# Regrouping the low-half weight computation between VectorE and GpSimd during attention weight preparation

A Trainium2 kernel in raw Bass, reviewed for correctness before it was run.

## The reference

~~~python
import numpy as np
import jax
import jax.numpy as jnp
def _softmax(x, axis=-1):
    return jax.nn.softmax(x, axis=axis)
def _gelu(x):
    return jax.nn.gelu(x, approximate=True)
def _silu(x):
    return jax.nn.silu(x)
def _sigmoid(x):
    return jax.nn.sigmoid(x)
def _layernorm(x, axis=-1, eps=1e-05):
    m = jnp.mean(x, axis=axis, keepdims=True)
    v = jnp.var(x, axis=axis, keepdims=True)
    return (x - m) / jnp.sqrt(v + eps)
def _scatter_add(tgt, idx, src, axis=0):
    return tgt.at[idx].add(src)
def _segment_sum(src, seg, n):
    return jax.ops.segment_sum(src, seg, n)
kernel_name = 'mk_sandwich_d2_jaxref_r8_0720e9'
def setup_inputs(seed: int=0):
    np.random.seed(seed)
    _w = jnp.asarray
    def _L0_attn_setup():
        import jax, jax.numpy as jnp
        import numpy as np
        D_MODEL = 256
        N_HEADS = 16
        D_K = 128
        EPS = 1e-05
        ROPE_BASE = 10000.0
        def rope(x):
            b, s, h, d = x.shape
            d2 = d // 2
            theta = 1.0 / ROPE_BASE ** (jnp.arange(0, d, 2, dtype=jnp.float32) / d)
            pos = jnp.arange(s, dtype=jnp.float32)
            freqs = pos[:, None] * theta[None, :]
            freqs = jnp.concatenate([freqs, freqs], axis=-1)
            cos = jnp.cos(freqs)[None, :, None, :]
            sin = jnp.sin(freqs)[None, :, None, :]
            x_rot = jnp.concatenate([-x[..., d2:], x[..., :d2]], axis=-1)
            return x * cos + x_rot * sin
        key = jax.random.key(seed)
        ks = jax.random.split(key, 10)
        hd = N_HEADS * D_K
        def xavier(k, shape):
            fan_in, fan_out = (shape[1], shape[0])
            lim = np.sqrt(6.0 / (fan_in + fan_out))
            return jax.random.uniform(k, shape, jnp.float32, -lim, lim)
        return {'h': jax.random.normal(ks[0], (2, 256, D_MODEL), jnp.float32), 'wq': xavier(ks[1], (hd, D_MODEL)), 'bq': jnp.zeros((hd,), jnp.float32), 'wk': xavier(ks[2], (hd, D_MODEL)), 'bk': jnp.zeros((hd,), jnp.float32), 'wv': xavier(ks[3], (hd, D_MODEL)), 'bv': jnp.zeros((hd,), jnp.float32), 'wo': xavier(ks[4], (D_MODEL, hd)), 'bo': jnp.zeros((D_MODEL,), jnp.float32), 'ln_g': jnp.ones((D_MODEL,), jnp.float32), 'ln_b': jnp.zeros((D_MODEL,), jnp.float32)}
    _L0_attn_in = _L0_attn_setup()
    def _L0_ffn_setup():
        import jax, jax.numpy as jnp
        import numpy as np
        BLOCK_SIZE = 32
        HIDDEN_SIZE = 256
        MLP_DIM = 2048
        NVFP4_LUT = jnp.array([0.0, 0.5, 1.0, 1.5, 2.0, 3.0, 4.0, 6.0, 0.0, -0.5, -1.0, -1.5, -2.0, -3.0, -4.0, -6.0], dtype=jnp.float32)
        def dequant_nvfp4(W_packed, scales, block=BLOCK_SIZE):
            N = W_packed.shape[0]
            low = W_packed & 15
            high = W_packed >> 4 & 15
            idx = jnp.stack([low, high], axis=-1).reshape(N, -1)
            vals = NVFP4_LUT[idx]
            K = vals.shape[1]
            vals = vals.reshape(N, K // block, block) * scales[:, :, None]
            return vals.reshape(N, K)
        key = jax.random.key(seed)
        ks = jax.random.split(key, 7)
        x = jax.random.normal(ks[0], (4, 32, HIDDEN_SIZE), dtype=jnp.float32)
        gate_W_packed = jax.random.randint(ks[1], (MLP_DIM, HIDDEN_SIZE // 2), 0, 32, dtype=jnp.int32)
        gate_scales = jax.random.uniform(ks[2], (MLP_DIM, HIDDEN_SIZE // BLOCK_SIZE), dtype=jnp.float32) * 0.1 + 0.001
        up_W_packed = jax.random.randint(ks[3], (MLP_DIM, HIDDEN_SIZE // 2), 0, 32, dtype=jnp.int32)
        up_scales = jax.random.uniform(ks[4], (MLP_DIM, HIDDEN_SIZE // BLOCK_SIZE), dtype=jnp.float32) * 0.1 + 0.001
        down_W_packed = jax.random.randint(ks[5], (HIDDEN_SIZE, MLP_DIM // 2), 0, 32, dtype=jnp.int32)
        down_scales = jax.random.uniform(ks[6], (HIDDEN_SIZE, MLP_DIM // BLOCK_SIZE), dtype=jnp.float32) * 0.1 + 0.001
        return {'x': x, 'gate_W_packed': gate_W_packed, 'gate_scales': gate_scales, 'up_W_packed': up_W_packed, 'up_scales': up_scales, 'down_W_packed': down_W_packed, 'down_scales': down_scales}
    _L0_ffn_in = _L0_ffn_setup()
    def _L1_attn_setup():
        import jax, jax.numpy as jnp
        import numpy as np
        B, L, D, H = (4, 512, 256, 16)
        HD = D // H
        EPS = 1e-09
        def phi(x):
            return jax.nn.elu(x) + 1.0
        key = jax.random.key(seed)
        k1, k2, k3 = jax.random.split(key, 3)
        x = jax.random.normal(k1, (B, L, D), dtype=jnp.float32)
        W_qkv = jax.random.normal(k2, (3 * D, D), dtype=jnp.float32) * D ** (-0.5)
        W_out = jax.random.normal(k3, (D, D), dtype=jnp.float32) * D ** (-0.5)
        return {'x': x, 'W_qkv': W_qkv, 'W_out': W_out}
    _L1_attn_in = _L1_attn_setup()
    def _L1_ffn_setup():
        import jax, jax.numpy as jnp
        import numpy as np
        HIDDEN = 256
        INTER = 688
        LUT_SIZE = 16
        def _ghost_linear(x, idx, lut):
            w = lut[idx]
            return jnp.einsum('bsh,oh->bso', x, w)
        key = jax.random.key(seed)
        k_x, k_lut, k_g, k_u, k_d = jax.random.split(key, 5)
        x = jax.random.normal(k_x, (2, 512, HIDDEN), dtype=jnp.float32)
        lut = jax.random.normal(k_lut, (LUT_SIZE,), dtype=jnp.float32) * 0.02
        gate_idx = jax.random.randint(k_g, (INTER, HIDDEN), 0, LUT_SIZE, dtype=jnp.int32)
        up_idx = jax.random.randint(k_u, (INTER, HIDDEN), 0, LUT_SIZE, dtype=jnp.int32)
        down_idx = jax.random.randint(k_d, (HIDDEN, INTER), 0, LUT_SIZE, dtype=jnp.int32)
        return {'x': x, 'lut': lut, 'gate_idx': gate_idx, 'up_idx': up_idx, 'down_idx': down_idx}
    _L1_ffn_in = _L1_ffn_setup()
    _d = {'L0_attn_h': _L0_attn_in['h'], 'L0_attn_wq': _L0_attn_in['wq'], 'L0_attn_bq': _L0_attn_in['bq'], 'L0_attn_wk': _L0_attn_in['wk'], 'L0_attn_bk': _L0_attn_in['bk'], 'L0_attn_wv': _L0_attn_in['wv'], 'L0_attn_bv': _L0_attn_in['bv'], 'L0_attn_wo': _L0_attn_in['wo'], 'L0_attn_bo': _L0_attn_in['bo'], 'L0_attn_ln_g': _L0_attn_in['ln_g'], 'L0_attn_ln_b': _L0_attn_in['ln_b'], 'L0_ffn_gate_W_packed': _L0_ffn_in['gate_W_packed'], 'L0_ffn_gate_scales': _L0_ffn_in['gate_scales'], 'L0_ffn_up_W_packed': _L0_ffn_in['up_W_packed'], 'L0_ffn_up_scales': _L0_ffn_in['up_scales'], 'L0_ffn_down_W_packed': _L0_ffn_in['down_W_packed'], 'L0_ffn_down_scales': _L0_ffn_in['down_scales'], 'L1_attn_W_qkv': _L1_attn_in['W_qkv'], 'L1_attn_W_out': _L1_attn_in['W_out'], 'L1_ffn_lut': _L1_ffn_in['lut'], 'L1_ffn_gate_idx': _L1_ffn_in['gate_idx'], 'L1_ffn_up_idx': _L1_ffn_in['up_idx'], 'L1_ffn_down_idx': _L1_ffn_in['down_idx']}
    _x0 = _d['L0_attn_h']
    _d['L0_attn_h'] = jax.random.normal(jax.random.fold_in(jax.random.key(seed), 1), (2, 512, 256), dtype=_x0.dtype)
    del _x0
    return _d
def reference(L0_attn_h, L0_attn_wq, L0_attn_bq, L0_attn_wk, L0_attn_bk, L0_attn_wv, L0_attn_bv, L0_attn_wo, L0_attn_bo, L0_attn_ln_g, L0_attn_ln_b, L0_ffn_gate_W_packed, L0_ffn_gate_scales, L0_ffn_up_W_packed, L0_ffn_up_scales, L0_ffn_down_W_packed, L0_ffn_down_scales, L1_attn_W_qkv, L1_attn_W_out, L1_ffn_lut, L1_ffn_gate_idx, L1_ffn_up_idx, L1_ffn_down_idx):
    def _L0_attn_ref(h, wq, bq, wk, bk, wv, bv, wo, bo, ln_g, ln_b):
        import jax, jax.numpy as jnp
        import numpy as np
        D_MODEL = 256
        N_HEADS = 16
        D_K = 128
        EPS = 1e-05
        ROPE_BASE = 10000.0
        def rope(x):
            b, s, h, d = x.shape
            d2 = d // 2
            theta = 1.0 / ROPE_BASE ** (jnp.arange(0, d, 2, dtype=jnp.float32) / d)
            pos = jnp.arange(s, dtype=jnp.float32)
            freqs = pos[:, None] * theta[None, :]
            freqs = jnp.concatenate([freqs, freqs], axis=-1)
            cos = jnp.cos(freqs)[None, :, None, :]
            sin = jnp.sin(freqs)[None, :, None, :]
            x_rot = jnp.concatenate([-x[..., d2:], x[..., :d2]], axis=-1)
            return x * cos + x_rot * sin
        residual = h
        mu = jnp.mean(h, axis=-1, keepdims=True)
        var = jnp.mean(jnp.square(h - mu), axis=-1, keepdims=True)
        x = (h - mu) * jax.lax.rsqrt(var + EPS) * ln_g + ln_b
        b, s, _ = x.shape
        q = (x @ wq.T + bq).reshape(b, s, N_HEADS, D_K)
        k = (x @ wk.T + bk).reshape(b, s, N_HEADS, D_K)
        v = (x @ wv.T + bv).reshape(b, s, N_HEADS, D_K)
        q = rope(q)
        k = rope(k)
        scale = 1.0 / np.sqrt(D_K)
        attn = jnp.einsum('bihd,bjhd->bhij', q, k) * scale
        causal = jnp.triu(jnp.ones((s, s), dtype=bool), k=1)
        attn = jnp.where(causal[None, None], -jnp.inf, attn)
        attn = jax.nn.softmax(attn, axis=-1)
        o = jnp.einsum('bhij,bjhd->bihd', attn, v).reshape(b, s, N_HEADS * D_K)
        return o @ wo.T + bo + residual
    def _L0_ffn_ref(x, gate_W_packed, gate_scales, up_W_packed, up_scales, down_W_packed, down_scales):
        import jax, jax.numpy as jnp
        import numpy as np
        BLOCK_SIZE = 32
        HIDDEN_SIZE = 256
        MLP_DIM = 2048
        NVFP4_LUT = jnp.array([0.0, 0.5, 1.0, 1.5, 2.0, 3.0, 4.0, 6.0, 0.0, -0.5, -1.0, -1.5, -2.0, -3.0, -4.0, -6.0], dtype=jnp.float32)
        def dequant_nvfp4(W_packed, scales, block=BLOCK_SIZE):
            N = W_packed.shape[0]
            low = W_packed & 15
            high = W_packed >> 4 & 15
            idx = jnp.stack([low, high], axis=-1).reshape(N, -1)
            vals = NVFP4_LUT[idx]
            K = vals.shape[1]
            vals = vals.reshape(N, K // block, block) * scales[:, :, None]
            return vals.reshape(N, K)
        B, S, H = x.shape
        xt = x.reshape(B * S, H)
        Wg = dequant_nvfp4(gate_W_packed, gate_scales)
        Wu = dequant_nvfp4(up_W_packed, up_scales)
        Wd = dequant_nvfp4(down_W_packed, down_scales)
        gate = jnp.einsum('th,nh->tn', xt, Wg)
        up = jnp.einsum('th,nh->tn', xt, Wu)
        gelu = jnp.tanh(0.7978845608028654 * (gate + 0.044715 * gate ** 3)) * gate * 0.5 + gate * 0.5
        inter = gelu * up
        out = jnp.einsum('tn,hn->th', inter, Wd)
        return out.reshape(B, S, H)
    def _L1_attn_ref(x, W_qkv, W_out):
        import jax, jax.numpy as jnp
        import numpy as np
        B, L, D, H = (4, 512, 256, 16)
        HD = D // H
        EPS = 1e-09
        def phi(x):
            return jax.nn.elu(x) + 1.0
        b, l, d = x.shape
        qkv = x @ W_qkv.T
        q, k, v = jnp.split(qkv, 3, axis=-1)
        q = q.reshape(b, l, H, HD).transpose(0, 2, 1, 3)
        k = k.reshape(b, l, H, HD).transpose(0, 2, 1, 3)
        v = v.reshape(b, l, H, HD).transpose(0, 2, 1, 3)
        q = phi(q)
        k = phi(k)
        kv_cumsum = jnp.cumsum(k * v, axis=2)
        k_cumsum = jnp.cumsum(k, axis=2)
        out = q * kv_cumsum / (q * k_cumsum + EPS)
        out = out.transpose(0, 2, 1, 3).reshape(b, l, d)
        return out @ W_out.T * HD ** (-0.5)
    def _L1_ffn_ref(x, lut, gate_idx, up_idx, down_idx):
        import jax, jax.numpy as jnp
        import numpy as np
        HIDDEN = 256
        INTER = 688
        LUT_SIZE = 16
        def _ghost_linear(x, idx, lut):
            w = lut[idx]
            return jnp.einsum('bsh,oh->bso', x, w)
        gate = _ghost_linear(x, gate_idx, lut)
        up = _ghost_linear(x, up_idx, lut)
        h = jax.nn.silu(gate) * up
        return _ghost_linear(h, down_idx, lut)
    x = L0_attn_h
    x = x + _layernorm(_L0_attn_ref(_layernorm(x, axis=-1), L0_attn_wq, L0_attn_bq, L0_attn_wk, L0_attn_bk, L0_attn_wv, L0_attn_bv, L0_attn_wo, L0_attn_bo, L0_attn_ln_g, L0_attn_ln_b), axis=-1)
    x = x + _layernorm(_L0_ffn_ref(_layernorm(x, axis=-1), L0_ffn_gate_W_packed, L0_ffn_gate_scales, L0_ffn_up_W_packed, L0_ffn_up_scales, L0_ffn_down_W_packed, L0_ffn_down_scales), axis=-1)
    x = x + _layernorm(_L1_attn_ref(_layernorm(x, axis=-1), L1_attn_W_qkv, L1_attn_W_out), axis=-1)
    x = x + _layernorm(_L1_ffn_ref(_layernorm(x, axis=-1), L1_ffn_lut, L1_ffn_gate_idx, L1_ffn_up_idx, L1_ffn_down_idx), axis=-1)
    return x
_drawn_inputs = setup_inputs
def setup_inputs(seed=0):
    import zlib
    import numpy as np
    out = dict(_drawn_inputs(seed))
    spreads = {'L0_attn_bq': (0.0, 0.8),
     'L0_attn_bk': (0.0, 0.8),
     'L0_attn_bv': (0.0, 0.1),
     'L0_attn_bo': (0.0, 0.1),
     'L0_attn_ln_g': (1.0, 0.6),
     'L0_attn_ln_b': (0.0, 0.1)}
    factors = {'L0_attn_wq': 4.982, 'L0_attn_wk': 4.585}
    for name, (base, spread) in spreads.items():
        noise = np.random.default_rng([zlib.crc32(name.encode()), seed]).standard_normal(out[name].shape)
        drawn = base * np.exp(spread * noise) if base else spread * noise
        out[name] = jnp.asarray(drawn.astype(out[name].dtype))
    for name, factor in factors.items():
        out[name] = (out[name] * factor).astype(out[name].dtype)
    return out
~~~

## The kernel before

This version passed the check below.

Parts that the change does not touch are left out, as marked.

~~~python
from contextlib import ExitStack
import concourse.bass as bass
from concourse import mybir
ALU = mybir.AluOpType
ACT = mybir.ActivationFunctionType
AX_X = mybir.AxisListType.X
F32 = mybir.dt.float32
F16 = mybir.dt.float16
BF16 = mybir.dt.bfloat16
FP8 = mybir.dt.float8e4
I32 = mybir.dt.int32
U16 = mybir.dt.uint16
U8 = mybir.dt.uint8
P = 128
B, S, D = 2, 512, 256
TPB = S // P
KC = D // P
HEADS, DK = 16, 128
HD = HEADS * DK
LN_EPS = 1e-5
MASKED = -1e30
X_SCALE = 16.0
W_SCALE = 256.0
P_SCALE = 64.0
UNITS = B * HEADS
TRI = TPB * (TPB + 1) // 2
W_COLS = 1024
W_PIECES = HEADS + 2
LOWS_AT = {-2: (1,), **{s: (s + 3,) for s in range(-1, HEADS - 1)}}
POOL_COLS = 3 * D
RESIDUAL_STEPS = {10: 0, 12: 1}
X0_NORM_AT = {2: (1, "nrm"), 7: (0, "xa"), 9: (1, "xa")}
BYTES_AT = tuple(range(UNITS - 6, UNITS - 2))
X0_TURN_AT = {4: 0, 5: 1}
MLP = 2048
M_TILES = MLP // P
NIBBLES = 2
Q_BLOCK = 32
Q_ROWS = Q_BLOCK // NIBBLES
Q_COLS = 512
Q_PIECES = 3 * MLP // Q_COLS
FP4_AS_FP8 = 64.0
DW = 1024
FT = D // P
ATT_SCALE = 16.0
CUM_EPS = 1e-9
OUT1_SCALE = (D // 16) ** -0.5
FFN_SCALE = 1 / W_SCALE
ATT1_SCALE = OUT1_SCALE / (ATT_SCALE * W_SCALE)
INTER = 688
I_TILES = -(-INTER // P)
LUT = 16
GU_COLS = KC * 2 * INTER
DOWN_COLS = I_TILES * D
HALF = P // 2
CHUNKS = tuple((c, min(512, GU_COLS - c)) for c in range(0, GU_COLS, 512)) + tuple(
    (GU_COLS + c, 512) for c in range(0, DOWN_COLS, 512))
PAIRS = len(CHUNKS)
LOOKUPS = 2 * PAIRS
HIT_AT = {12: 0, 13: 1, 14: 2, 15: 3, 16: 4, 18: 5, 20: 6, 25: 7, 28: 8}
LOOKED_UP_AT = {14: 0, 15: 1, 16: 2, 17: 3, 18: 4, 19: 5, 24: 6, 31: 7, 32: 8}
CODES_AT = {9: 0, 11: 1, 13: 2, 14: 3, 15: 4, 16: 5, 19: 6, 21: 7, 26: 8}
GATE_PAIRS = -(-GU_COLS // 512)
UNIT = S // 2
A_UNITS = 2 * B
ROWS_OF = ((0, TPB), (TPB, 2 * TPB), (TPB, TPB + 2), (TPB + 2, 2 * TPB))
# ... lines 67 to 69 left out
EVENTS = ((0, 0, "y"), (0, 0, "x"), (0, 1, "y"), (0, 1, "x"), (1, 0, "y"), (1, 0, "x"), (1, 2, "y"), (1, 2, "x"),
          (2, 0, "y"), (2, 0, "x"), (1, 3, "y"), (1, 3, "x"), (2, 2, "y"), (2, 2, "x"), (2, 3, "y"), (2, 3, "x"),
          (3, 0, "y"), (3, 2, "y"), (3, 3, "y"))
SHIFTED = tuple(e for e in EVENTS if e[:2] in ((0, 0), (0, 1), (1, 0), (1, 2), (2, 0), (2, 2)))
COPIED = ((0, 0), (0, 1), (3, 0))
SUMS = ((0, 0), (0, 1), (1, 3), (3, 0), (2, 3), (3, 2), (3, 3))
ADDS = ((0, 1), (1, 0), (1, 2), (2, 0), (1, 3), (2, 2), (2, 3), (3, 0), (3, 2), (3, 3))
TURNS = ((0, 0), (0, 1), (1, 0), (1, 1))
HALF_TURNS = ((2, 0), (2, 1), (2, 2), (3, 0), (3, 1), (2, 3), (3, 2), (3, 3))
def sandwich(nc, x_in, per_head, bqT, bkT, bvT, bo, gT, bT, ropes, w1T, packed, scales, codes, lut, out):
    with ExitStack() as ctx:
        def sb(name, shape, dt):
            return ctx.enter_context(nc.sbuf_tensor(name, shape, dt))
        def sem(name):
            return ctx.enter_context(nc.semaphore(name))
        bank = [ctx.enter_context(nc.psum_tensor(f"bank{i}", [P, 512], F32)) for i in range(8)]
# ... lines 86 to 247 left out
        a_wh = sem("a_wh")
        d_wl = sem("d_wl")
        t_proj = sem("t_proj")
        t_v = sem("t_v")
# ... lines 252 to 256 left out
        a_qkh = sem("a_qkh")
        a_vh = sem("a_vh")
        a_oh = sem("a_oh")
        d_max = sem("d_max")
        d_rope = sem("d_rope")
        d_pl = sem("d_pl")
        d_vl = sem("d_vl")
        a_rinv = sem("a_rinv")
        d_rinv = sem("d_rinv")
        d_ol = sem("d_ol")
        d_acc = sem("d_acc")
        d_x = sem("d_x")
        d_x0 = sem("d_x0")
        g_rot = sem("g_rot")
        g_qkl = sem("g_qkl")
        x_tok = x_in.rearrange("b (t p) d -> p (b t) d", p=P)
        out_tok = out.rearrange("b (t p) d -> p (b t) d", p=P)
        w1_dram = w1T.rearrange("(c p) n -> p c n", p=P)
        def w_high(j):
            return w_all_h[:, j, :] if j < HEADS else w1h[:, j - HEADS, :]
        def w_low(j):
            return w_all_l[:, j, :] if j < HEADS else w1l[:, j - HEADS, :]
        def of_head(h, w, c=0):
            o = w * D + c * DK
            n = D if w == 3 else DK
            return [a[:, h, o:o + n] for a in (w_all_h, w_all_l)]
        def lows_before(j):
            return min(j, HEADS), max(j - 1, 0)
        def q_piece(j):
            c0 = j // 3 * Q_COLS
            return j % 3, slice(c0, c0 + Q_COLS)
        def lookup(s):
            c0, n = CHUNKS[s // 2]
            rows = slice(s % 2 * HALF, (s % 2 + 1) * HALF)
            if c0 < GU_COLS:
                return c0, n, rows, wh[3][rows, c0:c0 + n], wl[3][rows, c0:c0 + n]
            return c0, n, rows, w2dh[rows, c0 - GU_COLS:c0 - GU_COLS + n], w2dl[rows, c0 - GU_COLS:c0 - GU_COLS + n]
        def unpack_beside(m):
            j = 3 * (m // 4 + 1) + m % 4
            return j if m % 4 < 3 and j < Q_PIECES else None
        def event(phase, part, what):
            return EVENTS.index((phase, part, what))
        def rows_of(part):
            return range(*ROWS_OF[part])
        def row_slice(part):
            return slice(*ROWS_OF[part])
        def y_halves(phase, part):
            passes = [e[:2] for e in SHIFTED if e[2] == "y"]
            return sum(len(rows_of(q)) // 2 for _, q in passes[:passes.index((phase, part))])
        def x_pass(phase, part):
            return [e[:2] for e in SHIFTED if e[2] == "x"].index((phase, part))
        def turn_bank(phase, b, c):
            return (proj_bank, S_bank[0])[c] if (phase, b) == (1, 0) else side_bank[c]
        def half_bank(phase, u):
            return side_bank[{(2, 1): 1, (3, 1): 1, (2, 3): 1}.get((phase, u), 0)]
        def half_turn(phase, u):
            return B * len(TURNS) + HALF_TURNS.index((phase, u))
# ... lines 314 to 317 left out
        def tokens(u):
            return slice(u * UNIT, (u + 1) * UNIT)
        def pieces_of(n):
            if RUN2 <= n < RUN3:
# ... lines 322 to 330 left out
        STEPS = range(-2, UNITS + 2)
# ... lines 332 to 336 left out
        def _(sp):
            def load_x(b):
                sp.dma_start(x[:, b * TPB:(b + 1) * TPB, :], x_tok[:, b * TPB:(b + 1) * TPB, :]).then_inc(s_x[b], 16)
            def load_w(j):
                if j >= 4:
                    by_dve, by_pool = lows_before(j - 3)
                    if by_pool:
                        sp.wait_ge(g_wl, by_pool)
                    sp.wait_ge(d_wl, by_dve)
                src = per_head[j] if j < HEADS else w1_dram[:, j - HEADS, :]
                sp.dma_start(stage[:, j % 4, :], src).then_inc(s_w[j % 4], 16)
            def load_fp4(j):
                w, cols = q_piece(j)
                if j >= 4:
                    sp.wait_ge(g_w32, NIBBLES * (j - 3))
                sp.dma_start(raw[:, j % 4, :], packed[w, :, cols]).then_inc(s_raw[j % 4], 16)
                sp.dma_start(scl[:, j % 4, :], scales[w, :, cols]).then_inc(s_raw[j % 4], 16)
            def turn(u):
                b, h, p = head(u)
# ... lines 356 to 367 left out
            for s in STEPS:
# ... lines 369 to 375 left out
                if s == HEADS + 4:
                    sp.dma_start(lut_row[:, :], lut.partition_broadcast(P)).then_inc(s_lut, 16)
                    by_dve, by_pool = lows_before(W_PIECES)
                    sp.wait_ge(d_wl, by_dve)
                    sp.wait_ge(g_wl, by_pool)
                    for j in range(4):
                        load_fp4(j)
# ... lines 383 to 388 left out
                c0, n, rows, _, _ = lookup(s)
                for h in range(2):
                    sp.dma_start(idx[h * HALF:(h + 1) * HALF, s % 4, 0:n], codes[rows, c0:c0 + n]).then_inc(s_idx[s % 4], 16)
            for part in (0, 2, 3):
                rows = row_slice(part)
                sp.wait_ge(d_x, ADDS.index((3, part)) + 1)
                sp.dma_start(out_tok[:, rows, :], x[:, rows, :]).then_inc(s_out, 16)
            sp.wait_ge(s_out, 16 * 3)
        @block.gpsimd
        def _(pool):
            pool.memset(identf[:, :], 0.0).then_inc(g_const, 1)
            pool.memset(identb[:, :], 0.0).then_inc(g_const, 1)
            pool.memset(maskb[:, :], 0.0).then_inc(g_const, 1)
            pool.memset(eps_ln[:, :], LN_EPS).then_inc(g_const, 1)
            pool.memset(minus_half[:, :], -0.5).then_inc(g_const, 1)
            pool.memset(zerob[:, :], 0.0).then_inc(g_const, 1)
            pool.memset(eps_twice[:, :], LN_EPS ** 2).then_inc(g_const, 1)
            pool.wait_ge(g_const, 7)
            for m in (identf, identb):
                pool.affine_select(out=m[:, :], in_=m[:, :], compare_op=ALU.not_equal, fill=1.0, base=0,
                                   pattern=[[-1, P]], channel_multiplier=1).then_inc(g_ident, 1)
            pool.affine_select(out=maskb[:, :], in_=maskb[:, :], compare_op=ALU.is_ge, fill=MASKED, base=0,
                               pattern=[[-1, P]], channel_multiplier=1).then_inc(g_ident, 1)
            pool.wait_ge(g_ident, 3)
            pool.tensor_tensor(twice[:, :], identf[:, 0:HALF], identf[:, HALF:P], ALU.add).then_inc(g_twice, 1)
            def low_w(j):
                pool.wait_ge(a_wh, j + 1)
                n = POOL_COLS if j < HEADS else W_COLS
                pool.tensor_tensor(w_low(j)[:, 0:n], stage[:, j % 4, 0:n], w_high(j)[:, 0:n], ALU.subtract).then_inc(g_wl, 1)
            def residual(b):
                pool.wait_ge(s_bo, 16)
                pool.wait_ge(a_xa, b + 1)
                for t in range(b * TPB, (b + 1) * TPB):
                    last = pool.tensor_tensor(xa[:, t, :], xa[:, t, :], bo_row[:, :], ALU.add)
                last.then_inc(g_res, 1)
            def rotate(u):
                b, h, p = head(u)
                low, high = slice(0, HALF), slice(HALF, P)
                cos_a, sin_a, cos_b, sin_b = (turned[:, p, i, :] for i in range(4))
                pool.wait_ge(d_rope, 2 * u + 2)
                if u:
                    pool.wait_ge(g_qkl, 2 * u)
                pieces = [j for k in range(-2, u - 1) for j in LOWS_AT.get(k, ())]
                pool.wait_ge(g_wl, len(pieces))
                if u - 2 in RESIDUAL_STEPS:
                    pool.wait_ge(g_res, RESIDUAL_STEPS[u - 2] + 1)
                for w, part in enumerate((low, high)):
                    pool.tensor_tensor(rr[low, w, :], cos_a[part], sin_b[part], ALU.subtract)
                    pool.tensor_tensor(rr[high, w, :], cos_b[part], sin_a[part], ALU.add).then_inc(g_rot, 1)
            def low_qk(u):
                b, h, p = head(u)
                pool.wait_ge(g_rot, 2 * u + 2)
                for w in range(2):
                    pool.wait_ge(a_qkh, 2 * u + w + 1)
                    pool.tensor_tensor(qkl[:, p, w, :], rr[:, w, :], qkh[:, p, w, :], ALU.subtract).then_inc(g_qkl, 1)
            def step(s):
                if there(s + 1):
                    rotate(s + 1)
                    low_qk(s + 1)
                for j in LOWS_AT.get(s, ()):
                    low_w(j)
                if s in RESIDUAL_STEPS:
                    residual(RESIDUAL_STEPS[s])
            def scaled(j):
                pool.wait_ge(d_bits, 2 * j + 2)
                if j >= 2:
                    pool.wait_ge(d_fl, NIBBLES * (j - 1))
                for c in range(NIBBLES):
                    code = bits[j % 2][:, c, :].bitcast(FP8)
                    pool.tensor_tensor(w32[j % 2][:, c, :], code, scl[:, j % 4, :], ALU.mult).then_inc(g_w32, 1)
            def low_inter(n, rows=P):
                pool.wait_ge(a_ih, n + 1)
                pool.tensor_tensor(il[n % 2][0:rows, :], inter[0:rows, n % 2, :], ih[n % 2][0:rows, :],
                                   ALU.subtract).then_inc(g_il, 1)
            def weights_of(u):
                rows = phi[u % 2][:, 1, :]
                pool.wait_ge(d_ksum, u + 1)
                pool.wait_ge(d_phi, 2 * u + 2)
                if u:
                    pool.wait_ge(d_att, u)
                pool.tensor_tensor(den, rows, k_sum, ALU.mult).then_inc(g_den, 1)
                pool.wait_ge(d_cum, u + 1)
                pool.tensor_tensor(num, rows, kv_sum, ALU.mult).then_inc(g_num, 1)
            def rstd_of(phase, part, what):
                n, rows = event(phase, part, what), row_slice(part)
                scale = 1.0 if what == "x" or (phase, part) in COPIED else ATT1_SCALE if phase == 2 else FFN_SCALE
                pool.wait_ge(d_var, n + 1)
                pool.tensor_scalar(var_eps[:, rows], mv[:, rows, 1], LN_EPS / scale ** 2, None, ALU.add).then_inc(g_var, 1)
                pool.wait_ge(g_var, n + 1)
                pool.tensor_tensor(rstd[:, rows], var_eps[:, rows], minus_half[:, rows], ALU.pow).then_inc(g_rstd, 1)
                pool.wait_ge(g_rstd, n + 1)
            def low_att(u):
                pool.wait_ge(a_atth, u + 1)
                if u >= 2:
                    pool.wait_ge(t_out1, u - 1)
                pool.tensor_tensor(attl[u % 2], att, atth[u % 2], ALU.subtract).then_inc(g_attl, 1)
            for s in STEPS:
                step(s)
# ... lines 487 to 548 left out
        def _(act):
# ... lines 550 to 552 left out
            act.wait_ge(g_const, 7)
            def std0_of(i, b, eps, scale=1.0):
                act.wait_ge(d_var0, b + 1)
                act.activation(std0[:, i, :], mv0[:, b, :, 1], ACT.Sqrt, bias=eps[:, 0:1], scale=scale).then_inc(a_std0, 1)
            def normal_x0(b, what):
                i = 1 if what == "nrm" else 2 + b
                dst, done = (nrm, a_nrm0) if what == "nrm" else (xa, a_xa)
                act.wait_ge(d_rstd0, 3)
                for t in range(TPB):
                    last = act.activation(dst[:, b * TPB + t, :], x[:, b * TPB + t, :], ACT.Identity,
                                          scale=rstd0[:, i, t:t + 1], bias=shift0[:, i, t:t + 1])
                last.then_inc(done, 1)
            def normal(part, dst, src):
                return [act.activation(dst[i], src[i], ACT.Identity, scale=rstd[:, t:t + 1], bias=shift[:, t:t + 1])
                        for i, t in enumerate(rows_of(part))]
            def sums_of(phase, part):
                if (phase, part) in COPIED:
                    return [nrm[:, t, :] for t in rows_of(part)]
                if phase == 2:
                    return [side_bank[t // 2 % 2][:, t % 2 * D:t % 2 * D + D] for t in rows_of(part)]
                return [acc_bank[t // 2 % 2][:, t % 2 * D:t % 2 * D + D] for t in rows_of(part)]
            def normal_y(phase, part):
                act.wait_ge(d_shift, SHIFTED.index((phase, part, "y")) + 1)
                for i, last in enumerate(normal(part, [nrm[:, t, :] for t in rows_of(part)], sums_of(phase, part))):
                    if i % 2:
                        last.then_inc(a_y, 1)
            def normal_x(phase, part):
                act.wait_ge(d_shift, SHIFTED.index((phase, part, "x")) + 1)
                normal(part, [nrm[:, t, :] for t in rows_of(part)], [x[:, t, :] for t in rows_of(part)])[-1].then_inc(a_nrm, 1)
            def high_xT0(b, cs=range(KC)):
                for c in cs:
                    act.wait_ge(d_xT, b * KC + c + 1)
                    act.activation(xTh[:, c, b * S:(b + 1) * S], xT[:, c, :], ACT.Copy).then_inc(a_xTh, 1)
            def high_w(j):
                act.wait_ge(s_w[j % 4], 16 * (j // 4 + 1))
                n = POOL_COLS if 0 < j < HEADS else W_COLS
                for cols in (slice(0, n), slice(n, W_COLS))[:1 if n == W_COLS else 2]:
                    last = act.activation(w_high(j)[:, cols], stage[:, j % 4, cols], ACT.Copy, scale=W_SCALE)
                if j:
                    last = act.activation(stage[:, j % 4, 0:n], stage[:, j % 4, 0:n], ACT.Copy, scale=W_SCALE)
                last.then_inc(a_wh, 1)
            def table(func):
                act.activation(unread[:, :], eps_ln[:, :], func)
            table(ACT.Sqrt)
            std0_of(0, 0, eps_twice, 1.0 + LN_EPS)
            high_w(0)
            high_xT0(0)
            high_w(1)
            std0_of(1, 1, eps_twice, 1.0 + LN_EPS)
            for b in range(B):
                std0_of(2 + b, b, eps_ln)
            table(ACT.Exp)
            def exp(u, q):
                b, h, p = head(u)
                row = row_bank[q][:, 0:(q + 1) * P]
                act.wait_ge(d_max, TPB * u + q + 1)
                act.activation(row, row, ACT.Exp, bias=nmax[:, p, q:q + 1],
                               accum_out=psum_row[:, p, q:q + 1]).then_inc(a_exp, 1)
            def high_p(u, q):
                b, h, p = head(u)
                if q == 0:
                    act.wait_ge(d_rinv, u + 1)
                    act.activation(rscaled[:, p, :], rinv[:, p, :], ACT.Copy, scale=P_SCALE).then_inc(a_rinv, 1)
                    act.wait_ge(a_rinv, u + 1)
                if u:
                    act.wait_ge(s_pT[q], 16 * u)
                act.activation(row_parts[q][:, :, 0, :], row_bank[q][:, 0:(q + 1) * P].rearrange("p (k n) -> p k n", n=P),
                               ACT.Copy, scale=rscaled[:, p, q:q + 1]).then_inc(a_ph, 1)
            def high_qk(u, w):
                b, h, p = head(u)
                act.wait_ge(g_rot, 2 * u + w + 1)
                if u >= 2:
                    act.wait_ge(t_S, TPB * (u - 1))
                act.activation(qkh[:, p, w, :], rr[:, w, :], ACT.Copy).then_inc(a_qkh, 1)
            def high_v(u):
                b, h, p = head(u)
                act.wait_ge(t_v, u + 1)
                act.activation(vh[:, p, :], o_bank[:, :], ACT.Copy, scale=1 / (X_SCALE * W_SCALE)).then_inc(a_vh, 1)
            def high_o(u):
                b, h, p = head(u)
# ... lines 633 to 660 left out
            def to_bytes(j):
                act.wait_ge(s_raw[j % 4], 32 * (j // 4 + 1))
                if j >= 4:
                    act.wait_ge(d_bits, 2 * (j - 3))
                act.activation(byte[:, j % 4, :], raw[:, j % 4, :], ACT.Copy).then_inc(a_byte, 1)
            def spread_entry(e):
                act.wait_ge(d_lut, 3)
                act.wait_ge(g_twice, 1)
                act.activation(spread[:, e, 0:HALF], twice[:, :], ACT.Copy, scale=lut_own[:, e:e + 1])
                act.activation(spread[:, e, HALF:P], twice[:, :], ACT.Copy, scale=lut_rest[:, e:e + 1]).then_inc(a_lut, 1)
            def high_fp4(j):
                w, cols = q_piece(j)
                for c in range(NIBBLES):
                    act.wait_ge(g_w32, NIBBLES * j + c + 1)
                    act.activation(fh[w][:, c, cols], w32[j % 2][:, c, :], ACT.Copy, scale=W_SCALE * FP4_AS_FP8).then_inc(a_fh, 1)
            def high_xT(phase, b):
                for c in range(KC):
                    act.wait_ge(t_xT, TURNS.index((phase, b)) * KC + c + 1)
                    act.activation(xTh[:, c, b * S:(b + 1) * S], turn_bank(phase, b, c)[:, :], ACT.Copy, scale=X_SCALE).then_inc(a_xTh, 1)
            def high_half(phase, u):
                act.wait_ge(t_xT, half_turn(phase, u) + 1)
                act.activation(xTh[:, :, tokens(u)], half_bank(phase, u)[:, :].rearrange("p (c n) -> p c n", n=UNIT),
                               ACT.Copy, scale=X_SCALE).then_inc(a_xTh, 1)
            def to_idx16(pair):
                n = CHUNKS[pair][1]
# ... lines 686 to 690 left out
                if pair >= 2:
                    act.wait_ge(d_hot, 2 * (pair - 1))
                act.activation(idx16[pair % 2][:, :, 0:n], idx[:, s:s + 2, 0:n], ACT.Copy).then_inc(a_idx16, 1)
            def looked_up(s):
                c0, n, rows, w_h, w_l = lookup(s)
                act.wait_ge(t_lut, s // 2 + 1)
                act.activation(w_h, side_bank[1 - s % 2][0:HALF, 0:n], ACT.Copy)
                act.activation(w_l, side_bank[1 - s % 2][HALF:P, 0:n], ACT.Copy).then_inc(a_w2, 1)
            def gated(n, func, rows=P, between=lambda: None):
                act.wait_ge(t_gate, n + 1)
                if n >= 2:
                    act.wait_ge(d_inter, n - 1)
                act.activation(gel[0:rows, n % 2, :], G_bank[n % 2][0:rows, :], func,
                               scale=1 / (X_SCALE * W_SCALE)).then_inc(a_gelu, 1)
                between()
                act.wait_ge(d_inter, n + 1)
                if n >= 2:
                    act.wait_ge(t_down, n - 1)
                act.activation(ih[n % 2][0:rows, :], inter[0:rows, n % 2, :], ACT.Copy).then_inc(a_ih, 1)
            def exponents(u):
                for w in range(2):
# ... lines 712 to 714 left out
                    act.activation(pos[:, w, :], qkv_bank(u, w)[:, :], ACT.Relu, scale=1 / (X_SCALE * W_SCALE))
                    act.activation(expo[:, w, :], qkv_bank(u, w)[:, :], ACT.Exp, scale=1 / (X_SCALE * W_SCALE)).then_inc(a_expo, 1)
            def high_att(u):
                act.wait_ge(d_att, u + 1)
                if u >= 2:
                    act.wait_ge(t_out1, u - 1)
                act.activation(atth[u % 2], att, ACT.Copy).then_inc(a_atth, 1)
            act.wait_ge(d_vec, 5)
            for s in STEPS:
# ... lines 724 to 813 left out
        def _(dve):
# ... lines 815 to 839 left out
            def shifted(phase, part, what):
                n, rows = event(phase, part, what), row_slice(part)
                dve.wait_ge(g_rstd, n + 1)
                dve.scalar_tensor_tensor(out=shift[:, rows], in0=mv[:, rows, 0], scalar=-1.0, in1=rstd[:, rows],
                                         op0=ALU.mult, op1=ALU.mult).then_inc(d_shift, 1)
            def row_tiles(a, part):
                return [a[:, t, :] for t in rows_of(part)]
# ... lines 847 to 855 left out
            def first_norm():
                dve.wait_ge(a_std0, 1)
                dve.reciprocal(rstd0[:, 0, :], std0[:, 0, :]).then_inc(d_rstd0, 1)
                dve.wait_ge(d_rstd0, 1)
                for t in range(TPB):
                    last = dve.tensor_scalar(nrm[:, t, :], x[:, t, :], mv0[:, 0, t, 0:1], rstd0[:, 0, t:t + 1],
                                             ALU.subtract, ALU.mult)
                last.then_inc(d_nrm0, 1)
            def other_norms():
                dve.wait_ge(a_std0, 4)
                dve.reciprocal(rstd0[:, 1:4, :], std0[:, 1:4, :]).then_inc(d_rstd0, 1)
                dve.wait_ge(d_rstd0, 2)
                for i, b in ((1, 1), (2, 0), (3, 1)):
                    last = dve.scalar_tensor_tensor(out=shift0[:, i, :], in0=mv0[:, b, :, 0], scalar=-1.0, in1=rstd0[:, i, :],
                                                    op0=ALU.mult, op1=ALU.mult)
                last.then_inc(d_rstd0, 1)
            def turned_x0(b, cs=range(KC)):
                for c in cs:
                    n = b * KC + c
                    dve.wait_ge(t_xT, n + 1)
                    dve.tensor_scalar(xT[:, c, :], (proj_bank if b else T_bank[c])[:, :], ln_g[:, c:c + 1], ln_b[:, c:c + 1],
                                      ALU.mult, ALU.add).then_inc(d_xT, 1)
            def low_xT0(b, cs=range(KC)):
                for c in cs:
                    dve.wait_ge(a_xTh, b * KC + c + 1)
                    dve.tensor_tensor(xTl[:, c, b * S:(b + 1) * S], xT[:, c, :], xTh[:, c, b * S:(b + 1) * S],
                                      ALU.subtract).then_inc(d_xTl, 1)
            def low_w(j):
                cols = slice(POOL_COLS if j else 0, W_COLS)
                dve.wait_ge(a_wh, j + 1)
                dve.scalar_tensor_tensor(out=w_low(j)[:, cols], in0=stage[:, j % 4, cols], scalar=W_SCALE,
                                         in1=w_high(j)[:, cols], op0=ALU.mult, op1=ALU.subtract).then_inc(d_wl, 1)
            def prepare(s):
                for j in LOWS_AT.get(s, ()):
                    if j < HEADS:
                        low_w(j)
            spread0(0)
            first_norm()
            low_w(0)
            dve.wait_ge(s_small, 16 * 5)
            for v, scale in ((ln_g, X_SCALE), (ln_b, X_SCALE), (bias_v, P_SCALE), (bias_q, X_SCALE * W_SCALE),
                             (bias_k, X_SCALE * W_SCALE)):
                dve.tensor_scalar(v[:, :], v[:, :], scale, None, ALU.mult).then_inc(d_vec, 1)
            dve.wait_ge(d_vec, 5)
            turned_x0(0)
            low_xT0(0)
            spread0(1)
            dve.wait_ge(s_rope, 16)
            def unpacked(j):
                r = byte[:, j % 4, :].bitcast(U16)
                low, high, sign = (bits[j % 2][:, i, :].bitcast(U16) for i in range(3))
                dve.wait_ge(a_byte, j + 1)
                if j >= 2:
                    dve.wait_ge(g_w32, NIBBLES * (j - 1))
                dve.tensor_scalar(low, r, 2, 0x1C1C, ALU.logical_shift_left, ALU.bitwise_and)
                dve.tensor_scalar(sign, r, 4, 0x8080, ALU.logical_shift_left, ALU.bitwise_and)
                dve.tensor_scalar(high, r, 2, 0x1C1C, ALU.logical_shift_right, ALU.bitwise_and).then_inc(d_bits, 1)
            def signed(j):
                r = byte[:, j % 4, :].bitcast(U16)
# ... lines 915 to 924 left out
            def rotate(u, w):
# ... lines 926 to 932 left out
                dve.scalar_tensor_tensor(out=turned[:, p, 2 * w + 1, :], in0=proj_bank[:, :], scalar=bias, in1=rope[:, 1, :],
                                         op0=ALU.add, op1=ALU.mult).then_inc(d_rope, 1)
            def inverse(u):
                b, h, p = head(u)
                dve.wait_ge(a_exp, TPB * (u + 1))
                dve.reciprocal(rinv[:, p, :], psum_row[:, p, :]).then_inc(d_rinv, 1)
            def low_p(u, q):
                b, h, p = head(u)
                dve.wait_ge(a_ph, TPB * u + q + 1)
                dve.scalar_tensor_tensor(out=row_parts[q][:, :, 1, :],
                                         in0=row_bank[q][:, 0:(q + 1) * P].rearrange("p (k n) -> p k n", n=P),
                                         scalar=rscaled[:, p, q:q + 1], in1=row_parts[q][:, :, 0, :],
                                         op0=ALU.mult, op1=ALU.subtract).then_inc(d_pl, 1)
            def low_v(u):
                b, h, p = head(u)
                dve.wait_ge(a_vh, u + 1)
                dve.scalar_tensor_tensor(out=vl[:, p, :], in0=o_bank[:, :], scalar=1 / (X_SCALE * W_SCALE), in1=vh[:, p, :],
                                         op0=ALU.mult, op1=ALU.subtract).then_inc(d_vl, 1)
            def low_o(u):
                b, h, p = head(u)
                dve.wait_ge(a_oh, u + 1)
                dve.scalar_tensor_tensor(out=ol[:, p, :], in0=o_bank[:, :], scalar=bias_v[:, h:h + 1], in1=oh[:, p, :],
                                         op0=ALU.add, op1=ALU.subtract).then_inc(d_ol, 1)
            def step(s):
                if there(s):
# ... lines 958 to 1003 left out
            def block_out(phase, part):
                if (phase, part) in COPIED:
                    return row_tiles(nrm, part)
                return [row_tile(side_bank if phase == 2 else acc_bank, t) for t in rows_of(part)]
            def take_sums(phase, part, scale):
                for t in rows_of(part):
                    if phase:
# ... lines 1011 to 1041 left out
            def low_fp4(j):
                w, cols = q_piece(j)
                for c in range(NIBBLES):
                    dve.wait_ge(a_fh, NIBBLES * j + c + 1)
                    dve.scalar_tensor_tensor(out=fl[w][:, c, cols], in0=w32[j % 2][:, c, :], scalar=W_SCALE * FP4_AS_FP8,
                                             in1=fh[w][:, c, cols], op0=ALU.mult, op1=ALU.subtract).then_inc(d_fl, 1)
            def low_xT(phase, b):
                for c in range(KC):
                    dve.wait_ge(a_xTh, TURNS.index((phase, b)) * KC + c + 1)
                    dve.scalar_tensor_tensor(out=xTl[:, c, b * S:(b + 1) * S], in0=turn_bank(phase, b, c)[:, :], scalar=X_SCALE,
                                             in1=xTh[:, c, b * S:(b + 1) * S],
                                             op0=ALU.mult, op1=ALU.subtract).then_inc(d_xTl, 1)
            def low_half(phase, u):
                dve.wait_ge(a_xTh, half_turn(phase, u) + 1)
                dve.scalar_tensor_tensor(out=xTl[:, :, tokens(u)],
                                         in0=half_bank(phase, u)[:, :].rearrange("p (c n) -> p c n", n=UNIT), scalar=X_SCALE,
                                         in1=xTh[:, :, tokens(u)], op0=ALU.mult, op1=ALU.subtract).then_inc(d_xTl, 1)
            def lut_halves():
                dve.wait_ge(s_lut, 16)
# ... lines 1061 to 1067 left out
                dve.wait_ge(d_lut, 2)
                dve.tensor_tensor(lut_rest[:, :], lut_own[:, :], lut_h[:, :], ALU.subtract).then_inc(d_lut, 1)
            def entries_hit(pair, part):
                n = CHUNKS[pair][1]
# ... lines 1072 to 1080 left out
            def product_of(n, rows=P):
# ... lines 1082 to 1085 left out
                dve.scalar_tensor_tensor(out=inter[0:rows, n % 2, :], in0=U_bank[n % 2][0:rows, :],
                                         scalar=1 / (X_SCALE * W_SCALE), in1=gel[0:rows, n % 2, :],
                                         op0=ALU.mult, op1=ALU.mult).then_inc(d_inter, 1)
            def feature(u, w):
                dve.wait_ge(a_expo, 2 * u + w + 1)
                if u >= 2:
                    dve.wait_ge(g_num, u - 1)
                dve.scalar_tensor_tensor(out=phi[u % 2][:, w, :], in0=expo[:, w, :], scalar=1.0, in1=pos[:, w, :],
                                         op0=ALU.min, op1=ALU.add).then_inc(d_phi, 1)
            def weighted(u):
                dve.wait_ge(t_qkv, 3 * u + 3)
                dve.wait_ge(d_phi, 2 * u + 1)
                dve.scalar_tensor_tensor(out=kv, in0=qkv_bank(u, 2)[:, :], scalar=ATT_SCALE / (X_SCALE * W_SCALE),
                                         in1=phi[u % 2][:, 0, :], op0=ALU.mult, op1=ALU.mult).then_inc(d_kv, 1)
                dve.wait_ge(d_kv, u + 1)
            def running_sums(u):
# ... lines 1102 to 1108 left out
                if u:
                    dve.wait_ge(g_den, u)
                dve.tensor_tensor_scan(k_sum, ones, keys, 0.0, ALU.mult, ALU.add).then_inc(d_ksum, 1)
                if u:
                    dve.wait_ge(g_num, u)
                dve.tensor_tensor_scan(kv_sum, ones, kv, 0.0, ALU.mult, ALU.add).then_inc(d_cum, 1)
            def inverted(u):
                dve.wait_ge(g_den, u + 1)
# ... lines 1117 to 1119 left out
            def attend(u):
                dve.wait_ge(d_den, 2 * u + 2)
                dve.wait_ge(g_num, u + 1)
                if u:
                    dve.wait_ge(g_attl, u)
                dve.tensor_tensor(att, num, den, ALU.mult).then_inc(d_att, 1)
            for s in STEPS:
                step(s)
# ... lines 1128 to 1287 left out
        def _(pe):
# ... lines 1289 to 1312 left out
            def lows_done(j):
                by_dve, by_pool = lows_before(j + 1)
                if by_pool:
                    pe.wait_ge(g_wl, by_pool)
                pe.wait_ge(d_wl, by_dve)
            def scores(u, q):
                b, h, p = head(u)
# ... lines 1320 to 1354 left out
            def weigh(u):
                b, h, p = head(u)
                pe.wait_ge(d_vl, min(u + 2, UNITS))
                for q in range(TPB):
                    pe.wait_ge(s_pT[q], 16 * (u + 1))
# ... lines 1360 to 1396 left out
            def open_sums(banks=acc_bank):
                for a in banks:
                    pe.matmul(a[:, :], identb[:, :], zerob[:, :], start=True, stop=False, skip_group_check=True)
            def turn_norm(phase, b, cols):
                pe.wait_ge(a_nrm, x_pass(phase - 1, b) + 1)
                for c in range(KC):
# ... lines 1403 to 1405 left out
            def turn_half(phase, u):
                if u == 3:
                    pe.wait_ge(d_nrm, phase - 1)
                else:
                    pe.wait_ge(a_nrm, x_pass(phase - 1, u if u >= B else 0) + 1)
                for c in range(KC):
                    for t in range(2):
# ... lines 1413 to 1578 left out
            for m in range(M_TILES):
# ... lines 1580 to 1583 left out
                if m:
                    down(RUN1 + m - 1, fp4_weights(0), all_rows)
            pe.wait_ge(g_wl, lows_before(W_PIECES)[1])
            for m in range(M_TILES):
                gate_up(RUN2 + m, fp4_weights(1), all_rows, beside_second, 2 * m)
# ... lines 1589 to 1616 left out
def kernel(**inputs):
# ... lines 1618 to 1659 left out
    args = [nc.dram_tensor(k, v.shape, mybir.dt.from_np(v.dtype), kind="ExternalInput").ap() for k, v in arrays.items()]
    args.append(nc.dram_tensor("out", (B, S, D), F32, kind="ExternalOutput").ap())
# ... lines 1662 to 1664 left out
~~~

## The change

Each staged weight piece is split into a scaled high half and a low remainder. Until now the remainder of the per-head pieces 1 to 15 was shared by column between GpSimd and VectorE, and ScalarE had to rescale the staged columns in place for GpSimd. The new version gives all sixteen per-head pieces whole to VectorE, which applies `W_SCALE` inside its `scalar_tensor_tensor`. GpSimd keeps only the two `w1` pieces. This removes fifteen ScalarE rescaling passes and takes work off GpSimd while it rotates q and k; `lows_before` and the GpSimd self-wait are recounted to match.

~~~diff
--- before.py
+++ after.py
@@ -26,9 +26,8 @@
 TRI = TPB * (TPB + 1) // 2
 W_COLS = 1024
 W_PIECES = HEADS + 2
 LOWS_AT = {-2: (1,), **{s: (s + 3,) for s in range(-1, HEADS - 1)}}
-POOL_COLS = 3 * D
 RESIDUAL_STEPS = {10: 0, 12: 1}
 X0_NORM_AT = {2: (1, "nrm"), 7: (0, "xa"), 9: (1, "xa")}
 BYTES_AT = tuple(range(UNITS - 6, UNITS - 2))
 X0_TURN_AT = {4: 0, 5: 1}
@@ -280,9 +279,9 @@
             o = w * D + c * DK
             n = D if w == 3 else DK
             return [a[:, h, o:o + n] for a in (w_all_h, w_all_l)]
         def lows_before(j):
-            return min(j, HEADS), max(j - 1, 0)
+            return min(j, HEADS), max(j - HEADS, 0)
         def q_piece(j):
             c0 = j // 3 * Q_COLS
             return j % 3, slice(c0, c0 + Q_COLS)
         def lookup(s):
@@ -412,10 +411,9 @@
             pool.wait_ge(g_ident, 3)
             pool.tensor_tensor(twice[:, :], identf[:, 0:HALF], identf[:, HALF:P], ALU.add).then_inc(g_twice, 1)
             def low_w(j):
                 pool.wait_ge(a_wh, j + 1)
-                n = POOL_COLS if j < HEADS else W_COLS
-                pool.tensor_tensor(w_low(j)[:, 0:n], stage[:, j % 4, 0:n], w_high(j)[:, 0:n], ALU.subtract).then_inc(g_wl, 1)
+                pool.tensor_tensor(w_low(j), stage[:, j % 4, :], w_high(j), ALU.subtract).then_inc(g_wl, 1)
             def residual(b):
                 pool.wait_ge(s_bo, 16)
                 pool.wait_ge(a_xa, b + 1)
                 for t in range(b * TPB, (b + 1) * TPB):
@@ -427,9 +425,9 @@
                 cos_a, sin_a, cos_b, sin_b = (turned[:, p, i, :] for i in range(4))
                 pool.wait_ge(d_rope, 2 * u + 2)
                 if u:
                     pool.wait_ge(g_qkl, 2 * u)
-                pieces = [j for k in range(-2, u - 1) for j in LOWS_AT.get(k, ())]
+                pieces = [j for k in range(-2, u - 1) for j in LOWS_AT.get(k, ()) if j >= HEADS]
                 pool.wait_ge(g_wl, len(pieces))
                 if u - 2 in RESIDUAL_STEPS:
                     pool.wait_ge(g_res, RESIDUAL_STEPS[u - 2] + 1)
                 for w, part in enumerate((low, high)):
@@ -445,9 +443,10 @@
                 if there(s + 1):
                     rotate(s + 1)
                     low_qk(s + 1)
                 for j in LOWS_AT.get(s, ()):
-                    low_w(j)
+                    if j >= HEADS:
+                        low_w(j)
                 if s in RESIDUAL_STEPS:
                     residual(RESIDUAL_STEPS[s])
             def scaled(j):
                 pool.wait_ge(d_bits, 2 * j + 2)
@@ -584,13 +583,11 @@
                     act.wait_ge(d_xT, b * KC + c + 1)
                     act.activation(xTh[:, c, b * S:(b + 1) * S], xT[:, c, :], ACT.Copy).then_inc(a_xTh, 1)
             def high_w(j):
                 act.wait_ge(s_w[j % 4], 16 * (j // 4 + 1))
-                n = POOL_COLS if 0 < j < HEADS else W_COLS
-                for cols in (slice(0, n), slice(n, W_COLS))[:1 if n == W_COLS else 2]:
-                    last = act.activation(w_high(j)[:, cols], stage[:, j % 4, cols], ACT.Copy, scale=W_SCALE)
-                if j:
-                    last = act.activation(stage[:, j % 4, 0:n], stage[:, j % 4, 0:n], ACT.Copy, scale=W_SCALE)
+                last = act.activation(w_high(j), stage[:, j % 4, :], ACT.Copy, scale=W_SCALE)
+                if j >= HEADS:
+                    last = act.activation(stage[:, j % 4, :], stage[:, j % 4, :], ACT.Copy, scale=W_SCALE)
                 last.then_inc(a_wh, 1)
             def table(func):
                 act.activation(unread[:, :], eps_ln[:, :], func)
             table(ACT.Sqrt)
@@ -880,12 +877,11 @@
                     dve.wait_ge(a_xTh, b * KC + c + 1)
                     dve.tensor_tensor(xTl[:, c, b * S:(b + 1) * S], xT[:, c, :], xTh[:, c, b * S:(b + 1) * S],
                                       ALU.subtract).then_inc(d_xTl, 1)
             def low_w(j):
-                cols = slice(POOL_COLS if j else 0, W_COLS)
                 dve.wait_ge(a_wh, j + 1)
-                dve.scalar_tensor_tensor(out=w_low(j)[:, cols], in0=stage[:, j % 4, cols], scalar=W_SCALE,
-                                         in1=w_high(j)[:, cols], op0=ALU.mult, op1=ALU.subtract).then_inc(d_wl, 1)
+                dve.scalar_tensor_tensor(out=w_low(j), in0=stage[:, j % 4, :], scalar=W_SCALE, in1=w_high(j),
+                                         op0=ALU.mult, op1=ALU.subtract).then_inc(d_wl, 1)
             def prepare(s):
                 for j in LOWS_AT.get(s, ()):
                     if j < HEADS:
                         low_w(j)
~~~

## The check

The check is the build for the chip, then a run in the instruction-level simulator with its race detector on. The run must end, and the outputs must be finite and agree with the reference within bounds. The ways it can end:

A. it passes
B. a data race: two accesses to the same memory (SBUF, PSUM or DRAM) that nothing orders, a PSUM bank conflict among them
C. a semaphore race: a wait that different increments can meet, or an increment or clear that is not ordered with a wait and can change what the wait sees
D. deadlock or hang: instructions wait on each other for ever, whether the build finds the cycle, the simulator stops, or the run times out
E. NaN or inf turns up in an output or on the way
F. wrong values: finite, but they differ from the reference by more than the check allows
G. a read of memory that was never written or still holds another tile's data, or an access out of bounds
H. the build refuses the kernel: no space, an operand or instruction that the hardware rules do not allow, or a check of the builder such as low-precision accumulation
I. the chip stops the program with an error

## The review, before the run

**Increments against waits.** VectorE increments `d_wl` once for `low_w(0)` and once per `prepare` for j = 1..15. That makes 16, at the same program points as before. GpSimd increments `g_wl` only for j = 16 (s = 13) and j = 17 (s = 14), 2 in all instead of 17. `lows_before(j)` returns `min(j, HEADS), max(j - HEADS, 0)`, which is exactly these counts:
- `lows_before(W_PIECES)` is (16, 2).
- `lows_before(17)` is (16, 1).
- For j up to 16 the GpSimd part is 0, and the guards `if by_pool:` skip that wait.
- The direct wait `pe.wait_ge(g_wl, lows_before(W_PIECES)[1])` becomes 2, which is reached.

**The `stage` ring (4 slots).** `load_w(j)` overwrites the slot of piece j-4 after `sp.wait_ge(d_wl, by_dve)` with by_dve = j-3. The largest j is 17, which needs 14 and no GpSimd count. Slots 0 and 1 then held pieces 12 and 13, both read by VectorE only. VectorE's read follows `dve.wait_ge(a_wh, j + 1)`, so ScalarE's read is covered as well. Before the fp4 loads, SP waits for `d_wl` 16 and `g_wl` 2, so the readers of pieces 14 to 17 are all finished.

**In-place scaling.** ScalarE now scales `stage` only for `j >= HEADS`, and those are the pieces GpSimd subtracts without a scale. VectorE reads unscaled data with `scalar=W_SCALE` for j < 16. No piece is scaled twice or missed. For the in-place pieces `a_wh` is raised by the second activation, as before.

**`w_all_l` and `w1l`.** Each piece has one writer and its own region. PE reads the per-head pieces after `lows_done(j)`, that is `d_wl` ≥ min(j+1, 16), and, for w1, after the direct `g_wl` wait. No reader of columns 0:768 is left depending on a GpSimd increment that no longer comes.

**Shapes and dtypes.** Per-head pieces are 3·256 + 256 = 1024 columns wide and the w1 pieces were already handled as 1024. The whole-width VectorE form already ran for j = 0, and the whole-width GpSimd form for j = 16 and 17. No new operand kind appears.

**Numerics.** `W_SCALE` is 256, a power of two, so scaling in ScalarE or inside the VectorE instruction gives the same fp32 value barring range limits. The low halves do not change.

**Deadlock.** VectorE already waited on `a_wh` j+1 at the same places for columns 768:1024. Every other wait is the same or weaker, so no new cycle can form.

**Lost transitive ordering.** GpSimd no longer learns of ScalarE's progress through `a_wh` for pieces 1 to 15.
- `rr` is still protected: `rotate` waits for `g_qkl` 2u, and `low_qk` waited for `a_qkh`.
- `qkl` is protected through `a_qkh`, behind which ScalarE waited for `t_S`.
- PE loses GpSimd's progress at `lows_done`. The old wait for piece u reached only `rotate(u-2)`, and in batch 1 it added nothing new, so the per-unit bank reuse cannot have rested on it.

**GpSimd's self-wait.** `pieces` keeps only j ≥ 16. For u ≤ 14 the wait is `pool.wait_ge(g_wl, 0)`, true at once and with nothing left to order. At u = 15 it is 1, ahead of `low_w(17)`; from u = 16 it is 2. The two `g_wl` increments therefore stay ordered.

**Least trust.** The zero-valued wait in `rotate` is new: the old list was never empty, and sibling code guards such waits. A greater-or-equal wait for zero is trivially met and changes no state. The other risk is a left-out line that still holds an old `g_wl` count or `POOL_COLS`, but every use in view goes through `lows_before` or has been edited.

Chances: A 0.88, B 0.03, C 0.02, D 0.03, E 0.005, F 0.01, G 0.005, H 0.015, I 0.005.

Forecast: A.

## The result

The version failed with a data race.

~~~text
RaceCondition: Serialization hazard (Pool instruction with Q7 core 4 writing SBUF partitions 64-79 then Pool instruction with Q7 core 0 writing SBUF partitions 64-79): the earlier instruction is Pool instruction #16 and engine Pool is only synchronized with Pool instructions through #15 when the current instruction issues; two Q7 cores both reading, or both writing, the same 16 SBUF partitions at the same time can corrupt data and hang the Pool engine (seen on trn2 hardware). Make the Pool engine wait for the earlier instruction's completion before it issues the current one.
Earlier instruction:
I-486 :  PL TensorTensor wait:S[g_ident]>=3 out=[dt.float32@twice_set:[[64, 128], [1, 64]]] in=[dt.float32@identf_set:[[128, 128], [1, 64]], dt.float32@identf_set+64:[[128, 128], [1, 64]]] op=AluOpType.add  update:S[g_twice]++1
Current instruction:
I-490 :  PL TensorTensor out=[dt.float32@rr_set+65536:[[1024, 64], [1, 512]]] in=[dt.float32@turned_set+1024:[[4096, 64], [1, 512]], dt.float32@turned_set+512:[[4096, 64], [1, 512]]] op=AluOpType.add  update:S[g_rot]++1
~~~

## The repair

A later version passed the same check. Against the failing version:

~~~diff
--- before.py
+++ after.py
@@ -420,18 +420,20 @@
                     last = pool.tensor_tensor(xa[:, t, :], xa[:, t, :], bo_row[:, :], ALU.add)
                 last.then_inc(g_res, 1)
             def rotate(u):
                 b, h, p = head(u)
                 low, high = slice(0, HALF), slice(HALF, P)
                 cos_a, sin_a, cos_b, sin_b = (turned[:, p, i, :] for i in range(4))
                 pool.wait_ge(d_rope, 2 * u + 2)
                 if u:
                     pool.wait_ge(g_qkl, 2 * u)
+                else:
+                    pool.wait_ge(g_twice, 1)
                 pieces = [j for k in range(-2, u - 1) for j in LOWS_AT.get(k, ()) if j >= HEADS]
                 pool.wait_ge(g_wl, len(pieces))
                 if u - 2 in RESIDUAL_STEPS:
                     pool.wait_ge(g_res, RESIDUAL_STEPS[u - 2] + 1)
                 for w, part in enumerate((low, high)):
                     pool.tensor_tensor(rr[low, w, :], cos_a[part], sin_b[part], ALU.subtract)
                     pool.tensor_tensor(rr[high, w, :], cos_b[part], sin_a[part], ALU.add).then_inc(g_rot, 1)
             def low_qk(u):
                 b, h, p = head(u)
~~~

## Why

**The fault.** The failing version removes the only thing that made GpSimd wait for its own `twice` instruction before the first `rotate`. The line that changed the ordering is in `rotate`:

`pieces = [j for k in range(-2, u - 1) for j in LOWS_AT.get(k, ()) if j >= HEADS]`

together with `if j >= HEADS:` in the Pool `step`.

**Order on GpSimd, before the change.** The queue runs seven memsets, `pool.wait_ge(g_const, 7)`, three `affine_select`, `pool.wait_ge(g_ident, 3)`, then the `twice` add. Step -2 then ran `low_w(1)`, since `LOWS_AT` maps -2 to `(1,)`. Step -1 ran `rotate(0)`. There `range(-2, -1)` gives only k = -2, so `pieces` was `[1]` and the wait was `g_wl` ≥ 1. `low_w(1)` follows `twice` in the queue and covers all 128 partitions. Its completion therefore meant that every core had also finished its share of `twice`.

**Order after the change.** Piece 1 is below `HEADS`, so `low_w(1)` is gone from GpSimd and `pieces` is empty. `pool.wait_ge(g_wl, 0)` holds at once. For u = 0 the `g_qkl` wait is skipped by `if u:`, and -2 is not in `RESIDUAL_STEPS`. Only `pool.wait_ge(d_rope, 2 * u + 2)` is left, and by the message it does not carry the completion of `twice`. Pool "is only synchronized with Pool instructions through #15", and the message gives I-486, the `twice` add, as #16. The wait `S[g_ident]>=3` on I-486 fits as the source of that last point.

**The two instructions.** I-486 writes `twice` on 128 partitions, and the tool gives partitions 64-79 to Q7 core 4. I-490 writes `rr_set+65536` with a row of 1024, which is start partition 64. Its inputs at `turned` offsets 1024 and 512 start at partition 0. That is `rr[high, w, :]` at w = 0, the sum of `cos_b[low]` and `sin_a[low]`. Here core 0 writes partitions 64-79. The bytes are different (`twice` and `rr`). The hazard is two cores writing the same sixteen partitions with nothing ordering them.

It can only be the u = 0 call. Every later `rotate` waits for `g_qkl` 2u, raised by `low_qk(u - 1)`, which runs after `twice`.

**The repair.** The `else:` with `pool.wait_ge(g_twice, 1)` is the whole of it. In the code shown `g_twice` is raised once, by the `twice` instruction itself, so the wait holds `rotate(0)` until that instruction has completed. That is a real order between the two writes, not a silenced check, and the repaired version passed. The empty `g_wl` wait stays and does no harm. The regrouping of the low halves, the new `lows_before` and the ScalarE scaling are untouched by the repair, so they could stay; what had to be put back was the order that went when `low_w(1)` left GpSimd.

**Not settled.** Nothing shows whether the two instructions would ever overlap in time. The exact rule by which the tool assigns cores to a 64-partition instruction is also not printed. The message fits a count from the instruction's first partition, but that is inferred.

## On a chip

The tool message says that two Q7 cores both writing the same 16 partitions at once can corrupt data and hang the Pool engine, and that this was seen on trn2 hardware. The Trainium skill's "GPSIMD Engine Reference" confirms that consecutive Pool instructions do not hold the cores back from one another. No run shows an overlap here, and `rotate(0)` still waits for `d_rope`, so actual harm on a chip may be rare; the order is simply not guaranteed.

## The review in hindsight

The review reached the right line and cleared it: "For u ≤ 14 the wait is `pool.wait_ge(g_wl, 0)`, true at once and with nothing left to order." It then named this wait as the place of least trust, but judged only whether a wait for zero is harmless: "trivially met and changes no state". What the old wait had ordered was never asked.

The code held a clue. `rotate` reads no low weight half, so a GpSimd wait on GpSimd's own `g_wl` could not be there for that data. It kept earlier Pool instructions out of `rotate`, whose `rr[high, w, :]` write takes its inputs from partitions 0-63 at w = 0. Listing the Pool queue at u = 0 would have shown `twice` as the last instruction before `rotate(0)`, with no Pool wait on `g_twice`.

The section on lost transitive ordering checked `rr`, `qkl` and PE, but went buffer by buffer. Two instructions on different tensors in the same partitions fell outside that method. The counts and the `stage` ring analysis were sound.

## What to carry to other kernels

When work moves off GpSimd, treat each wait of GpSimd on its own semaphore as an order between Q7 cores, and list which earlier Pool instructions it covered by coming later in the queue. If the wait shrinks to zero, find what now covers those instructions, on the first trip above all, where `if u:` guards skip some of the other waits. For a Pool instruction with any operand that does not start at partition 0, check it against every Pool instruction not yet known complete, and later Pool instructions against it, by partitions and not only by tensor.
